# A change to a kernel

A Trainium2 kernel in Tile. Each change is traced through the code before it is run; then its result is given, and at the end why.

## The inputs

From the reference program:

~~~python
kernel_name = 'mk_conv_seq_d2_conv_nchw256_7e3a4a'
~~~

The reference program's inputs, by name, type and shape:

~~~text
x: float32 [2, 256, 64, 64]
L0_conv_mask: float32 [2, 1, 32, 32]
L0_conv_Wq: float32 [256, 256]
L0_conv_bq: float32 [256]
L0_conv_Wk: float32 [256, 256]
L0_conv_bk: float32 [256]
L0_conv_Wv: float32 [256, 256]
L0_conv_bv: float32 [256]
L0_conv_Wf: float32 [256, 512]
L0_conv_bf: float32 [256]
L1_conv_qkv_w: float32 [256, 768]
L1_conv_qkv_b: float32 [768]
L1_conv_out_w: float32 [256, 256]
L1_conv_out_b: float32 [256]
L1_conv_ca_w1: float32 [256, 64]
L1_conv_ca_b1: float32 [64]
L1_conv_ca_w2: float32 [64, 256]
L1_conv_ca_b2: float32 [256]
L1_conv_sa_w1: float32 [64, 4, 7, 7]
L1_conv_sa_b1: float32 [64]
L1_conv_bn1_g: float32 [64]
L1_conv_bn1_b: float32 [64]
L1_conv_bn1_m: float32 [64]
L1_conv_bn1_v: float32 [64]
L1_conv_sa_w2: float32 [256, 1, 7, 7]
L1_conv_sa_b2: float32 [256]
L1_conv_bn2_g: float32 [256]
L1_conv_bn2_b: float32 [256]
L1_conv_bn2_m: float32 [256]
L1_conv_bn2_v: float32 [256]
~~~

## The kernel

This version passes the check below. Parts that the changes do not touch are left out, as marked.

~~~python
import math
from collections import deque
from contextlib import ExitStack
import concourse.bass as bass
import concourse.tile as tile
from concourse import mybir
from concourse.masks import make_identity
from concourse._compat import with_exitstack
F32 = mybir.dt.float32
I32 = mybir.dt.int32
AF = mybir.ActivationFunctionType
ALU = mybir.AluOpType
AX = mybir.AxisListType
PSUM = bass.MemoryType.PSUM
B, C, H, W = 2, 256, 64, 64
N = H * W
P = 128
KC = C // P
CH = 512
NCHUNK = N // CH
HEADS0, HD0 = 8, 32
NPAIR = HEADS0 // 2
HG = 4
NMB = N // P
PB = 4
NPIECE = NMB // PB
AHEAD = 2
EB = 8
DN = 8
EARLY = 8
HEADS1, HD1 = 4, 64
WS = 8
NW = W // WS
CR = 64
KS, PAD = 7, 3
WP = W + 2 * PAD
RB = 30
BLOCKS = ((0, 0, 24), (17, 24, 40), (34, 40, 64))
HALVES = (slice(0, 64), slice(64, 128))
NG = C // 4
UG = 4
UQ = UG // 4
NU = NG // UG
UW = UG * KS
EPS = 1e-5
ROOM = 4 * len(BLOCKS) * UG * WP
SCALE0 = 1.0 / math.sqrt(HD0)
SAFE = 60.0
@with_exitstack
def conv_seq_kernel(ctx: ExitStack, tc: tile.TileContext, a, out):
    nc = tc.nc
    const = ctx.enter_context(tc.tile_pool(name="const", bufs=1))
    dram = ctx.enter_context(tc.tile_pool(name="dram", bufs=1, space=bass.MemoryType.DRAM))
    psum = ctx.enter_context(ExitStack())
    ps = {}
    def psum_layout(name, pairs, ones):
        psum.close()
        for k, n in (("pair", pairs), ("one", ones)):
            ps[k] = psum.enter_context(
                tc.tile_pool(name=f"ps{name}{k}", bufs=n, space=PSUM)
            )
    def psum2(name):
        return ps["pair"].tile([P, 2, CH], F32, tag="s", name=name)
    def psum1(name):
        return ps["one"].tile([P, CH], F32, tag="h", name=name)
    psum_layout("0", 3, 2)
    ident = const.tile([P, P], F32, name="ident")
    make_identity(nc, ident)
    ones = const.tile([P, P], F32, name="ones")
    nc.gpsimd.memset(ones, 1.0)
    headsum = const.tile([P, 32], F32, name="headsum")
# ... lines 72 to 74 left out
    keysum = const.tile([P, HEADS0, 4, HEADS0], F32, name="keysum")
# ... lines 76 to 78 left out
    foldsum = const.tile([P, 3, 4, HEADS0], F32, name="foldsum")
    nc.gpsimd.memset(foldsum, 0.0)
    for h in range(HEADS0):
        n, rows = (0, 32) if h < HG else (1 + (h - HG) // 2, 64)
        p = rows * (h % HG if h < HG else h % 2)
        nc.gpsimd.memset(foldsum[p : p + rows, n, :, h : h + 1], 1.0)
    foldsum = foldsum.rearrange("p n i h -> p n (i h)")
    xo = const.tile([P, KC, WS, WP], F32, name="xo")
    nc.gpsimd.memset(xo, 0.0)
    cbias1 = const.tile([P, NU], F32, name="cbias1")
    q_s = {
        (b, c): dram.tile([P, KC * CH], F32, name=f"qs_{b}_{c}")
        for b in range(B)
        for c in range(NCHUNK)
    }
    inv_s = {
        (b, c): dram.tile([HG, KC, 4, P], F32, name=f"invs_{b}_{c}")
        for b in range(B)
        for c in range(NCHUNK)
    }
    mask_s = dram.tile([B, NCHUNK, CH], F32, name="masks")
    x_s = dram.tile([B, len(BLOCKS), P, NG, WP], F32, name="xs")
    w_s = dram.tile([NU, P, 2 * 32 * UW], F32, name="ws")
    k_s, v_s = (
        {
            (b, g, p): dram.tile([P, PB * P], F32, name=f"{n}s_{b}_{g}_{p}")
# ... lines 105 to 111 left out
    def weight(name, shape, src):
        t = const.tile(shape, F32, name=name)
        pending.append((t, src))
        return t
    wf = weight("WfT", [P, 2 * KC, C], a["WfT"].rearrange("(k p) o -> p k o", p=P))
# ... lines 117 to 124 left out
    cb1 = const.tile([P, 1], F32, name="ca_b1")
    cw2 = const.tile([P, C], F32, name="ca_w2")
    for h in range(2):
        pending.append((cb1[64 * h : 64 * h + 64], a["ca_b1"]))
        pending.append((cw2[64 * h : 64 * h + 64], a["ca_w2"]))
    zero_s = dram.tile([P, 2 * 32 * UW], F32, name="zeros")
    r1_s = dram.tile([32 + 4, NU, UW], F32, name="r1s")
    r2_s = dram.tile([32 + 4, NU, 4, UW // 4], F32, name="r2s")
    def prepare(mk, cwp):
        h2 = H // 2
        m3s, mhs = [], []
        for b in range(B):
            m3 = mk.tile([h2, 3, h2 + 2], F32, tag="m3", name=f"m3_{b}")
# ... lines 138 to 144 left out
            nc.gpsimd.dma_start(m3[h2 - 1 : h2, 2, 1 : h2 + 1], a["mask"][b][h2 - 1 : h2, :])
            m3s.append(m3)
        rows = 32 + 4
        bn1 = cwp.tile([rows, NG, 5], F32, name="bn1")
# ... lines 149 to 151 left out
        raw1 = cwp.tile([rows, NG, KS], F32, name="raw1")
# ... lines 153 to 156 left out
        bj = cwp.tile([P, NU, 5], F32, name="bj")
# ... lines 158 to 160 left out
        bn2 = cwp.tile([rows, 2, 16, 10], F32, name="bn2")
# ... lines 162 to 170 left out
        raw2 = cwp.tile([rows, 16, 4, KS], F32, name="raw2")
# ... lines 172 to 177 left out
        m1 = cwp.tile([rows, NG, KS], F32, name="m1")
        nc.gpsimd.memset(m1, 0.0)
        m2 = cwp.tile([rows, NU, 4, UQ, KS], F32, name="m2")
        nc.gpsimd.memset(m2, 0.0)
        zero = cwp.tile([P, 2 * 32 * UW], F32, name="zero")
# ... lines 183 to 191 left out
        for b, m3 in enumerate(m3s):
            nc.vector.tensor_copy(m3[:, :, 0:1], m3[:, :, 1:2])
            nc.vector.tensor_copy(m3[:, :, h2 + 1 : h2 + 2], m3[:, :, h2 : h2 + 1])
            mid = mk.tile([h2, h2 + 2], F32, tag="mid", name=f"mid_{b}")
            nc.vector.tensor_scalar_mul(mid, m3[:, 1], 0.75)
            mv = mk.tile([h2, 2, h2 + 2], F32, tag="mv", name=f"mv_{b}")
            mh = mk.tile([h2, 2, h2, 2], F32, tag="mh", name=f"mh_{b}")
# ... lines 199 to 202 left out
            m75 = mk.tile([h2, 2, h2], F32, tag="m75", name=f"m75_{b}")
            nc.vector.tensor_scalar_mul(m75, mv[:, :, 1 : h2 + 1], 0.75)
            for o in range(2):
                nc.vector.scalar_tensor_tensor(
                    mh[:, :, :, o], mv[:, :, 2 * o : 2 * o + h2], 0.25, m75, ALU.mult, ALU.add
                )
            for c in range(NCHUNK):
                dst = mask_s[b, c].rearrange("(w r o x) -> o r w x", w=NW, r=4, o=2)
                for o in range(2):
# ... lines 212 to 229 left out
        ):
            g, beta, mean, var, cbias = (t[:, :, i] for i in range(5))
            sc, sh = (cwp.tile(list(g.shape), F32, name=name + i) for i in ("_sc", "_sh"))
            nc.vector.tensor_scalar_add(sc, var, EPS)
            norms.append((g, beta, mean, cbias, sc, sh))
        for n in norms:
            nc.scalar.activation(n[4], n[4], AF.Sqrt)
        yield
        for g, beta, mean, cbias, sc, sh in norms:
            nc.vector.reciprocal(sc, sc)
            nc.vector.tensor_mul(sc, sc, g)
            nc.vector.tensor_sub(sh, cbias, mean)
# ... lines 242 to 277 left out
        yield
    def spread(row, n):
        f = row.shape[-1]
        return row.rearrange("p u f -> u p f").to_broadcast([NU, n, f])
    def bands():
# ... lines 283 to 287 left out
        for q in range(4):
            for dy in range(KS):
# ... lines 290 to 293 left out
                nc.sync.dma_start(
                    band1[:, at0 : at0 + step * (n - 1) + 1 : step, :], spread(r1_s[k : k + 1], n)
                )
                yield
                for i in range(4):
                    at0, step = p0 * 256 + 128 + i * 32 + m0, 256 + 1
                    nc.sync.dma_start(
                        band2[:, at0 : at0 + step * (n - 1) + 1 : step, :],
                        spread(r2_s[k : k + 1, :, i], n),
                    )
                    yield
            for i in range(4):
                at0 = 32 * q * 256 + 128 + i * 32 + 1
                nc.sync.dma_start(
                    band2[:, at0 : at0 + RB, :], spread(r2_s[32 + q : 33 + q, :, i], RB)
                )
                yield
    nm = const.tile([P, B * NCHUNK], F32, name="nm")
    flag = const.tile([1, 1], I32, name="flag")
    warm = const.tile([1, 1], F32, name="warm")
    with (
        tc.tile_pool(name="mk", bufs=2) as mk,
        tc.tile_pool(name="w0", bufs=1) as w0,
        tc.tile_pool(name="st0", bufs=2) as st0,
        tc.tile_pool(name="x0", bufs=1) as x0,
        tc.tile_pool(name="cw", bufs=1) as cwp,
        tc.manual_schedule(),
    ):
        wqk = []
        for n in ("WqT", "WkT", "WvT"):
            t = w0.tile([P, KC, C], F32, name=n)
            nc.scalar.dma_start(t, a[n].rearrange("(k p) o -> p k o", p=P))
            wqk.append(t)
        wq, wk, wv = wqk
        bias = {}
        for n in ("bq", "bk"):
            t = w0.tile([P, KC], F32, name=n)
# ... lines 331 to 333 left out
            bias[n] = t
        chunks = [(b, c) for b in range(B) for c in range(NCHUNK)]
        xs0 = []
        def load_chunk():
            if len(xs0) == len(chunks):
                return
            b, c = chunks[len(xs0)]
            x = x0.tile([P, KC, CH], F32, name=f"x0_{b}_{c}")
            src = a["x"][b].rearrange("(k p) h w -> p k (h w)", p=P)
            nc.sync.dma_start(x, src[:, :, c * CH : (c + 1) * CH])
            xs0.append(x)
        def norms(i, tops):
            s = psum1(f"nrm_{i}")
            for n in range(2 * KC):
                s_ = s[32 * n : 32 * n + 32, 0 : CH // 4]
                nc.tensor.matmul(s_, headsum, tops[:, n, :], start=True, stop=True)
            nc.vector.tensor_reduce(nm[:, i : i + 1], s[:, 0 : CH // 4], AX.X, ALU.max)
# ... lines 351 to 355 left out
        for i, (b, c) in enumerate(chunks):
            load_chunk()
            x = xs0[i]
            sq = st0.tile([P, 2 * KC, CH], F32, tag="sq", name=f"sq_{b}_{c}")
            tops = st0.tile([P, 2 * KC, CH // 4], F32, tag="top4", name=f"top4_{b}_{c}")
            for n, w in (("q", wq), ("k", wk)):
# ... lines 362 to 374 left out
                t = st0.tile([P, KC, CH], F32, tag=n, name=f"{n}st_{b}_{c}")
                bt = bias["b" + n]
                for g in range(KC):
                    nc.scalar.activation(
                        t[:, g, :], s[:, g, :], AF.Identity, bias=bt[:, g : g + 1]
                    )
                nc.scalar.activation(sq[:, 0:KC] if n == "q" else sq[:, KC:], t, AF.Square)
                if n == "q":
                    nc.sync.dma_start(q_s[b, c], t.rearrange("p g n -> p (g n)"))
                else:
                    for g in range(KC):
                        nc.sync.dma_start(k_s[b, g, c], t[:, g, :])
# ... lines 387 to 396 left out
        top = w0.tile([P, 1], F32, name="top")
        for i, (b, c) in enumerate(chunks):
# ... lines 399 to 409 left out
            v = st0.tile([P, KC, 4, P], F32, tag="v", name=f"vst_{b}_{c}")
# ... lines 411 to 419 left out
            elif i == 1:
                nc.tensor.matmul(row[0:1, 0:P], top, ident, start=True, stop=True)
                qk2 = w0.tile([1, 2], F32, name="qk2")
# ... lines 423 to 425 left out
                prod = w0.tile([1, 1], F32, name="prod")
# ... lines 427 to 444 left out
    def by_columns(out, weights, x, start, stop):
        for o in range(0, weights.shape[-1], 32):
            nc.tensor.matmul(
                out[o : o + 32], weights[:, o : o + 32], x, start=start, stop=stop
            )
    def pipeline(arm, shifted, pools):
        fp, xpool, gp, wp, avp, ctx_conv = pools
        cpool = ctx_conv.enter_context(tc.tile_pool(name=f"conv{arm}", bufs=1))
        ep = ctx_conv.enter_context(tc.tile_pool(name=f"e{arm}", bufs=EB))
        att = ExitStack()
        kvp = att.enter_context(tc.tile_pool(name=f"kv{arm}", bufs=AHEAD + 1))
        qp = att.enter_context(tc.tile_pool(name=f"q{arm}", bufs=2))
        psum_layout(f"att{arm}", 2, 3)
        slots = [
            (b, c, g, m)
            for b in range(B)
            for c in range(NCHUNK)
            for g in range(KC)
            for m in range(NMB)
# ... lines 464 to 467 left out
        later = deque()
        stages = deque()
        def at(delay, action):
            later.append((now[0] + delay, action))
        def load_piece(n):
            if n * PB >= len(slots):
                return
            b, c, g, m = slots[n * PB]
            p = m // PB
            nm_ = f"{arm}_{b}_{c}_{g}_{p}"
            k = kvp.tile([P, PB * P], F32, tag="k", name=f"k{nm_}")
            nc.sync.dma_start(k, k_s[b, g, p])
            v = kvp.tile([P, PB, P], F32, tag="v", name=f"v{nm_}")
            nc.sync.dma_start(v, v_s[b, g, p].rearrange("p (m d) -> p m d", m=PB))
            kts[b, c, g, p], vts[b, c, g, p] = k, v
        def load_q(b, c):
            q = qp.tile([P, KC, CH], F32, tag="q", name=f"q{arm}_{b}_{c}")
            nc.sync.dma_start(q, q_s[b, c].rearrange("p (g n) -> p g n", g=KC))
            qts[b, c] = q
        def load_x(b, c):
            x = xpool.tile([P, KC, CH], F32, tag="x", name=f"x{arm}_{b}_{c}")
            src = a["x"][b].rearrange("(k p) h w -> p k (h w)", p=P)
            nc.sync.dma_start(x, src[:, :, c * CH : (c + 1) * CH])
            xts[b, c] = x
            mc = gp.tile([P, CH], F32, tag="mc", name=f"mc{arm}_{b}_{c}")
            nc.sync.dma_start(mc, mask_s[b, c].partition_broadcast(P))
            mts[b, c] = mc
        def row_max(b, c, g):
            q = qts[b, c]
            mx = gp.tile([P, 4, HG, NCHUNK], F32, tag="mx", name=f"mx{arm}_{b}_{c}_{g}")
            for p in range(NPIECE):
                k = kvp.tile([P, PB * P], F32, tag="k", name=f"kx{arm}_{b}_{c}_{g}_{p}")
                nc.sync.dma_start(k, k_s[b, g, p])
                for nb in range(4):
                    for hh in range(2):
                        s = psum2(f"s1{arm}_{b}_{c}_{g}_{nb}_{p}_{hh}")
                        for h in range(2):
                            j = 2 * hh + h
                            r = slice(32 * j, 32 * j + 32)
                            nc.tensor.matmul(
                                s[:, h, :],
                                q[r, g, nb * P : (nb + 1) * P],
                                k[r, :],
                                start=True,
                                stop=True,
                            )
                        nc.vector.tensor_reduce(
                            mx[:, nb, 2 * hh : 2 * hh + 2, p], s, AX.X, ALU.max
                        )
            neg = gp.tile([P, 4, HG], F32, tag="neg", name=f"neg{arm}_{b}_{c}_{g}")
            nc.vector.tensor_reduce(neg, mx, AX.X, ALU.max, negate=True)
            rows = gp.tile([P, CH], F32, tag="rows", name=f"rows{arm}_{b}_{c}_{g}")
            for j in range(HG):
                s = psum2(f"sh{arm}_{b}_{c}_{g}_{j}")
                r = slice(32 * j, 32 * j + 1)
                for nb in range(4):
                    nc.tensor.matmul(
                        s[r, 0, nb * P : (nb + 1) * P],
                        neg[:, nb, j : j + 1],
                        ident,
                        start=True,
                        stop=True,
                    )
                nc.vector.tensor_copy(rows[r, :], s[r, 0, :])
            return rows
        shift = [None]
        def scores(i):
            b, c, g, m = slots[i]
            if shifted and m == 0:
                shift[0] = row_max(b, c, g)
            k, q = kts[b, c, g, m // PB], qts[b, c]
            cols = slice((m % PB) * P, (m % PB + 1) * P)
            one, pair = psum1(f"s{arm}_{i}_0"), psum2(f"s{arm}_{i}_1")
            last = psum1(f"s{arm}_{i}_2")
            heads = [one, pair[:, 0, :], pair[:, 1, :], last]
            parts = [(one, 0), (pair, slice(1, 3)), (last, 3)]
            for j in range(HG):
                r = slice(32 * j, 32 * j + 32)
                for o in HALVES:
                    nc.tensor.matmul(
                        heads[j][o], k[r, cols][:, o], q[r, g, :], start=True, stop=not shifted
                    )
            if shifted:
                for j in range(HG):
                    r = slice(32 * j, 32 * j + 1)
                    for o in HALVES:
                        nc.tensor.matmul(
                            heads[j][o], ones[r, o], shift[0][r, :], start=False, stop=True
                        )
            e = es[i] = ep.tile([P, HG, CH], F32, tag="e", name=f"e{arm}_{i}")
            def exp(tile, h):
                nc.scalar.activation(e[:, h, :], tile, AF.Exp, scale=SCALE0)
            for part in parts[:-1]:
                exp(*part)
            return lambda: exp(*parts[-1])
        def fold(total, b, c, g):
            if g == 0:
                t = cpool.tile([P, 2 * 32 * UW], F32, tag="w0", name=f"fold{arm}_{b}_{c}")
                folds[b, c] = [t[:, n * CH : (n + 1) * CH] for n in range(3)]
            rows = 32 * (g + 1)
            for k in range(P // rows):
                for h in range(HG):
                    dst = folds[b, c][0 if g == 0 else 1 + h // 2]
                    p = rows * (h if g == 0 else h % 2)
                    nc.gpsimd.dma_start(
                        dst[p : p + rows],
                        total[rows * k : rows * k + rows, h, :],
                        accum_op=ALU.add if k else ALU.bypass,
                    )
        def products(i):
            b, c, g, m = slots[i]
            chains = 1 if (b, c) == (B - 1, NCHUNK - 1) else 2
            if m == 0:
                acc[0] = avp.tile([P, CH], F32, tag="av", name=f"av{arm}_{i}")
                acc[1] = ep.tile([P, HG, CH], F32, tag="sum", name=f"sum{arm}_{i}", bufs=3)
                totals[b, c, g] = acc[1]
                if chains == 2:
                    room = cpool.tile([P, ROOM], F32, tag="room", name=f"odd{arm}_{i}")
                    acc[2] = room[:, 0 : HG * CH].rearrange("p (h n) -> p h n", h=HG)
            av = acc[0]
            e, v = es[i], vts[b, c, g, m // PB]
            start, stop = m == 0, m == NMB - 1
            for j in range(HG):
                r = slice(32 * j, 32 * j + 32)
                nc.tensor.matmul(av[r, :], v[:, m % PB, r], e[:, j, :], start=start, stop=stop)
            e = es.pop(i)
            if m < chains:
                first[m] = e
            else:
                total = acc[1 + m % chains]
                nc.vector.tensor_add(total, first.pop(m % chains, total), e)
            if stop and chains == 2:
                nc.vector.tensor_add(acc[1], acc[1], acc[2])
            if stop:
                if g == 0:
                    fts[b, c] = fp.tile([P, KC, CH], F32, tag="f", name=f"f{arm}_{b}_{c}")
                f = fts[b, c]
                nc.scalar.copy(f[:, g, :], av)
                if chains == 2:
                    fold(totals.pop((b, c, g)), b, c, g)
                if g == 0:
                    return
                both = [] if chains == 2 else [totals.pop((b, c, gg)) for gg in range(KC)]
                parts = folds.pop((b, c), [])
                inv = fp.tile([P, P], F32, tag="inv", name=f"inv{arm}_{i}")
                rd = fp.tile([P, KC, 4, P], F32, tag="rd", name=f"rd{arm}_{i}")
                def denominators():
                    s = psum2(f"dn{arm}_{i}")
                    terms = [
                        (keysum[:, h].rearrange("p i h -> p (i h)"), both[h // HG][:, h % HG, :])
                        for h in range(HEADS0 if both else 0)
                    ]
                    terms += [(foldsum[:, n], part) for n, part in enumerate(parts)]
                    for n, (weights, x) in enumerate(terms):
                        for q in range(4):
                            r = slice(32 * q, 32 * q + 32)
                            nc.tensor.matmul(
                                s[r, 0, 0:P],
                                weights,
                                x[:, q * P : (q + 1) * P],
                                start=(n == 0),
                                stop=(n == len(terms) - 1),
                            )
                    nc.scalar.copy(inv, s[:, 0, 0:P])
                def store_inv(engines):
                    for q in range(4):
                        engines[q % len(engines)].dma_start(
                            inv_s[b, c][:, :, q].rearrange("h g n -> g h n"),
                            inv[32 * q : 32 * q + HEADS0],
                        )
                def spread(engines):
                    for h in range(HG):
                        engines[h % len(engines)].dma_start(
                            rd[32 * h : 32 * h + 32].rearrange("p g q n -> p (g q n)"),
                            inv_s[b, c][h].rearrange("g q n -> (g q n)").partition_broadcast(32),
                        )
                late = EB + 1 if (b, c) == (0, 0) else 0
                at(DN, denominators)
                at(DN + 1, lambda: nc.vector.reciprocal(inv, inv))
                queues = (nc.gpsimd,)
                if (b, c) == (B - 1, NCHUNK - 1):
                    queues = (nc.sync, nc.gpsimd)
                at(DN + 1, lambda: store_inv(queues))
                at(DN + 1, lambda: spread(queues))
                at(DN + 7 + late, lambda: nc.vector.tensor_mul(f, f, rd.rearrange("p g q n -> p g (q n)")))
        def stage(b, c):
            x, f = xts.pop((b, c)), fts.pop((b, c))
            tag = f"{arm}_{b}_{c}"
            mc = mts.pop((b, c))
            s = psum2(f"hy{tag}")
            t = gp.tile([P, KC, CH], F32, tag="t", name=f"t{tag}")
            x1 = gp.tile([P, KC, CH], F32, tag="x1", name=f"x1{tag}")
            xw = [x[:, kc, :].rearrange("p (r w c) -> p w r c", r=WS, w=NW) for kc in range(KC)]
            for half in range(2):
                for oc in range(KC):
                    for kc in range(KC * half, KC * half + KC):
                        by_columns(
                            s[:, oc, :],
                            wf[:, kc, oc * P : (oc + 1) * P],
                            f[:, kc - KC, :] if half else xw[kc],
                            start=(kc == 0),
                            stop=(kc == 2 * KC - 1),
                        )
            for oc in range(KC):
                nc.scalar.activation(
                    t[:, oc, :], s[:, oc, :], AF.Identity, bias=bf[:, oc : oc + 1]
                )
            for oc in range(KC):
                nc.vector.tensor_mul(t[:, oc, :], t[:, oc, :], mc)
                win = "p (w r c) -> p w r c"
                nc.vector.tensor_add(
                    x1[:, oc, :].rearrange(win, w=NW, r=WS),
                    t[:, oc, :].rearrange(win, w=NW, r=WS),
                    xw[oc],
                )
            nxt = (b, c + 1) if c + 1 < NCHUNK else (b + 1, 0)
            if nxt[0] < B:
                load_x(*nxt)
            yield True
            half = CH // 2
            toks = [slice(half * h, half * h + half) for h in range(2)]
            s = psum2(f"ca1{tag}")
            for kc in range(KC):
                for h in range(2):
                    by_columns(
                        s[64 * h : 64 * h + 64, 0, 0:half],
                        cw1[:, kc, :],
                        x1[:, kc, toks[h]],
                        start=(kc == 0),
                        stop=(kc == KC - 1),
                    )
            gt = gp.tile([P, half], F32, tag="g", name=f"g{tag}")
            nc.scalar.activation(gt, s[:, 0, 0:half], AF.Relu, bias=cb1)
            yield
            s = psum2(f"ca2{tag}")
            for oc in range(KC):
                for h in range(2):
                    r = slice(64 * h, 64 * h + 64)
                    nc.tensor.matmul(
                        s[:, h, half * oc : half * oc + half],
                        cw2[r, oc * P : (oc + 1) * P],
                        gt[r, :],
                        start=True,
                        stop=True,
                    )
            t = gp.tile([P, KC, CH], F32, tag="t", name=f"sg{tag}")
            for oc in range(KC):
                nc.scalar.activation(
                    t[:, oc, :].rearrange("p (h n) -> p h n", h=2),
                    s[:, :, half * oc : half * oc + half],
                    AF.Tanh,
                    bias=cb2[:, oc : oc + 1],
                    scale=0.5,
                )
            u = wp.tile([P, KC, CH], F32, tag="u", name=f"u{tag}")
            nc.vector.scalar_tensor_tensor(u, t, 1.0, x1, ALU.add, ALU.mult)
            yield True
            qks, es_, mxs, sums = [], [], [], []
            def project(hc):
                s = psum2(f"qk{tag}_{hc}")
                for j in range(2):
                    o = (KC * j + hc) * P
                    for kc in range(KC):
                        by_columns(
                            s[:, j, :],
                            wqkv[:, kc, o : o + P],
                            u[:, kc, :],
                            start=(kc == 0),
                            stop=(kc == KC - 1),
                        )
                return s
            def project_out(hc, s):
                qk = wp.tile([P, 2, CH], F32, tag=f"qk{hc}", name=f"qk{tag}_{hc}")
                for j in range(2):
                    n = KC * j + hc
                    nc.scalar.activation(
                        qk[:, j, :],
                        s[:, j, :],
                        AF.Identity,
                        bias=bqkv[:, n : n + 1],
                        scale=0.5 * HD1**-0.5 if j == 0 else 0.5,
                    )
                qks.append(qk)
            def window_scores(hc):
                qk = qks[hc]
                s = psum2(f"sc{tag}_{hc}")
                for t in range(4):
                    for w in range(2):
                        for h in range(2):
                            r = slice(64 * h, 64 * h + 64)
                            p = 64 * ((w + t) % 2)
                            tok = slice(t * P + 64 * w, t * P + 64 * w + 64)
                            nc.tensor.matmul(
                                s[p : p + 64, h, 64 * t : 64 * t + 64],
                                qk[r, 0, tok],
                                qk[r, 1, tok],
                                start=True,
                                stop=True,
                            )
                e = wp.tile([P, 8, 64], F32, tag=f"ew{hc}", name=f"ew{tag}_{hc}")
                nc.scalar.copy(
                    e.rearrange("p (h n) k -> p h (n k)", h=2), s[:, :, 0 : 4 * 64]
                )
                mx = gp.tile([P, 8], F32, tag=f"mxw{hc}", name=f"mxw{tag}_{hc}")
                nc.vector.tensor_reduce(mx, e, AX.X, ALU.max, negate=True)
                es_.append(e)
                mxs.append(mx)
            def window_exp(hc):
                e, mx = es_[hc], mxs[hc]
                rs = gp.tile([P, 8], F32, tag=f"rsw{hc}", name=f"rsw{tag}_{hc}")
                for n in range(8):
                    nc.scalar.activation(
                        e[:, n, :],
                        e[:, n, :],
                        AF.Exp,
                        bias=mx[:, n : n + 1],
                        accum_out=rs[:, n : n + 1],
                    )
                sums.append(rs)
            def normalise(hc):
                e, rs = es_[hc], sums[hc]
                nc.vector.reciprocal(rs, rs)
                nc.vector.tensor_mul(e, e, rs.unsqueeze(2).to_broadcast([P, 8, 64]))
            project_out(0, project(0))
            yield True
            window_scores(0)
            yield
            s = project(1)
            window_exp(0)
            project_out(1, s)
            yield True
            window_scores(1)
            normalise(0)
            yield
            v = wp.tile([P, 4, C], F32, tag="vw", name=f"vw{tag}")
            s = psum2(f"vw{tag}")
            sv = s.rearrange("p a (t o) -> p (a t) o", t=2)
            for t in range(4):
                for kc in range(KC):
                    by_columns(
                        sv[:, t, :],
                        u[:, kc, t * P : (t + 1) * P],
                        wqkv[:, kc, 2 * C : 3 * C],
                        start=(kc == 0),
                        stop=(kc == KC - 1),
# ... lines 813 to 834 left out
            pt = wp.tile([P, 2, 2, KC, 2, 64], F32, tag="pt", name=f"pt{tag}")
# ... lines 836 to 853 left out
            for kc in range(KC):
                ot = wp.tile([P, CH], F32, tag=f"ew{kc}", name=f"ot{tag}_{kc}")
                ots.append(ot)
                nc.scalar.activation(
                    ot.rearrange("p (t w q) -> p w t q", t=4, w=2),
# ... lines 859 to 864 left out
            y = gp.tile([P, KC, CH], F32, tag="t", name=f"y{tag}")
# ... lines 866 to 877 left out
            for oc in range(KC):
# ... lines 879 to 883 left out
                for n, (x0, _, _) in enumerate(BLOCKS):
# ... lines 885 to 887 left out
                    for h in range(2):
                        q = 2 * oc + h
                        p = 32 * q + 1 - x0
                        eng = nc.sync if h == 1 and (b, c) == (B - 1, NCHUNK - 1) else nc.gpsimd
                        eng.dma_start(
                            x_s[b, n, p + r0 : p + r1].rearrange("r g w -> g r w"),
# ... lines 894 to 897 left out
        staged, held = [], deque()
        def convolve():
            nb = len(BLOCKS)
            early, xcs, ycs = [], [], []
            room = cpool.tile([P, ROOM], F32, tag="room", name=f"xe{arm}")
            room = room.rearrange("p (k n g w) -> p k n g w", k=4, n=nb, g=UG)
            for k in range(4):
                early.append(room[:, k])
            for k in range(2):
                t = cpool.tile([P, B * nb, WP], F32, name=f"yc{arm}{k}")
                nc.gpsimd.memset(t, 0.0)
                ycs.append(t)
            xs, ws, ys = {}, {}, {}
            weights = deque([*range(1, NU), 1])
            dst = out.rearrange("b (g i) r w -> b i r g w", i=4)
            def load_w(u):
                if u >= NU:
                    return
                n = 2 * 32 * UW
                if u == 0:
                    t = cpool.tile([P, n], F32, tag="w0", name=f"w{arm}{u}")
                else:
                    t = ep.tile([P, HG, CH], F32, tag="e", name=f"w{arm}{u}")
                    t = t.rearrange("p h n -> p (h n)")[:, 0:n]
                nc.sync.dma_start(t, w_s[u])
                ws[u] = t
            def load_x(k):
                u, images = items[k]
                x = xs[k] = early[k % 4] if k < EARLY else xcs[k % 4]
                for i, b in enumerate(images):
                    nc.sync.dma_start(
                        x[:, nb * i : nb * i + nb].rearrange("p n g w -> p n (g w)"),
                        x_s[b, :, :, UG * u : UG * u + UG, :].rearrange("n p g w -> p n (g w)"),
                    )
            def load_rows(k):
                while len(xs) < min(k + 1, len(items)) and (
                    staged or B - 1 not in items[len(xs)][1]
                ):
                    load_x(len(xs))
            def conv1(k):
                if k >= len(items):
                    return
                u, images = items[k]
                n = nb * len(images)
                w = ws[u][:, 0 : 32 * UW].rearrange("p (m g d) -> p g d m", g=UG, d=KS)
                s = psum1(f"c1{arm}{k}")
                for d in range(KS):
                    for j in range(4):
                        nc.tensor.matmul(
                            s[32 * j : 32 * j + 32, 0 : n * W],
                            w[:, j, d, :],
                            xs[k][:, 0:n, j, d : d + W],
                            start=(d == 0),
                            stop=(d == KS - 1),
                        )
                y = ys[k] = ycs[k % 2]
                nc.scalar.activation(
                    y[:, 0:n, PAD : PAD + W],
                    s[:, 0 : n * W].rearrange("p (n x) -> p n x", x=W),
                    AF.Relu,
                    bias=cbias1[:, u : u + 1],
                )
            def conv2(k):
                u, images = items[k]
                n = nb * len(images)
                y = ys.pop(k)
                w = ws[u][:, 32 * UW :].rearrange("p (m d) -> p d m", d=KS)
                tiles = [psum2(f"c2{arm}{k}_{hh}") for hh in range(2)]
                for d in range(KS):
                    for j in range(4):
                        r = slice(32 * j, 32 * j + 32)
                        for o in HALVES:
                            nc.tensor.matmul(
                                tiles[j // 2][o, j % 2, 0 : n * W],
                                w[r, d, o],
                                y[r, 0:n, d : d + W],
                                start=(d == 0),
                                stop=(d == KS - 1),
                            )
                zs = []
                for m in range(len(images)):
                    z = pool.tile([P, 4, nb * W], F32, tag="z", name=f"z{arm}{k}_{m}", bufs=4)
                    for hh in range(2):
                        nc.scalar.activation(
                            z[:, 2 * hh : 2 * hh + 2, :],
                            tiles[hh][:, :, m * nb * W : (m + 1) * nb * W],
                            AF.Tanh,
                            scale=0.5,
                        )
                    nc.scalar.activation(z, z, AF.Copy, bias=0.25, scale=0.25)
                    zs.append(z.rearrange("p j (n x) -> p j n x", x=W))
                while held:
                    held.popleft()()
                return zs
            def gate(k, zs):
                u, images = items[k]
                for m, b in enumerate(images):
                    z = zs[m]
                    x = xs[k][:, nb * m : nb * m + nb, :, PAD : PAD + W]
                    nc.vector.tensor_mul(z, z, x.rearrange("p n g x -> p g n x"))
                    engines = (nc.gpsimd, nc.sync)
                    if k >= len(items) - 2:
                        engines = (nc.scalar, nc.sync)
                    elif staged and k < EARLY:
                        engines = (nc.gpsimd, nc.scalar)
                    stores = 0
                    for n, (x0, r0, r1) in enumerate(BLOCKS):
                        for i in range(4):
                            p = 32 * i + 1 - x0
                            stores += 1
                            args = (
                                dst[b, i, r0:r1, UG * u : UG * u + UG, :],
                                z[p + r0 : p + r1, :, n, :],
                            )
                            eng = engines[stores % len(engines)]
                            if eng is nc.scalar:
                                held.append(lambda a=args: nc.scalar.dma_start(*a))
                            else:
                                eng.dma_start(*args)
                if k == len(items) - 1:
                    while held:
                        held.popleft()()
            def more():
                if staged and not xcs:
                    for n in range(3):
                        t = ep.tile([P, HG, CH], F32, tag="sum", name=f"xl{arm}{n}", bufs=3)
                        t = t.rearrange("p h n -> p (h n)")[:, 0 : B * nb * UG * WP]
                        xcs.append(t.rearrange("p (n g w) -> p n g w", n=B * nb, g=UG, w=WP))
                    xcs.append(pool.tile([P, B * nb, UG, WP], F32, name=f"xl{arm}3"))
                    load_rows(EARLY + 3)
                return bool(xcs)
            load_rows(3)
            load_w(0)
            pool = yield
            for _ in range(4):
                load_w(weights.popleft())
            conv1(0)
            yield
            for k, (u, images) in enumerate(items):
                while len(xs) <= k + 1 < len(items):
                    if not more():
                        yield
                conv1(k + 1)
                yield
                more()
                z = conv2(k)
                yield
                more()
                gate(k, z)
                if xcs or k + 4 < EARLY:
                    load_rows(k + 4)
                if weights and (weights[0] <= 1 + EB or k >= EARLY):
                    load_w(weights.popleft())
        def run_later():
            for _ in range(len(later)):
                due, action = later.popleft()
                if due <= now[0]:
                    action()
                else:
                    later.append((due, action))
        def run_stages():
            while stages:
                waits = next(stages[0], stages)
                if waits is not stages:
                    return waits
                stages.popleft()
        banded = bands()
        nc.scalar.activation(warm, ones[0:1, 0:1], AF.Exp)
        load_q(0, 0)
        for n in range(AHEAD):
            load_piece(n)
        load_x(0, 0)
        for i in range(2):
            scores(i)()
        for i, (b, c, g, m) in enumerate(slots):
            now[0] = i
            if (b, c, g, m) == (B - 1, NCHUNK - 1, 0, 16):
                for _ in banded:
                    pass
                conv = convolve()
                next(conv)
            if m % PB == 0:
                load_piece(i // PB + AHEAD)
            if g == KC - 1 and m == 0:
                nxt = (b, c + 1) if c + 1 < NCHUNK else (b + 1, 0)
                if nxt[0] < B:
                    load_q(*nxt)
            rest = scores(i + 2) if i + 2 < len(slots) else None
            products(i)
            if rest:
                rest()
            if g == KC - 1 and m == NMB - 1:
                late = EB + 5 if (b, c) == (0, 0) else 0
                at(DN + 8 + late, lambda b=b, c=c: stages.append(stage(b, c)))
            run_later()
            if i % 5 == 1:
                next(banded, None)
            if i % 4 == 0:
                run_stages()
        psum.close()
        att.close()
        psum_layout(f"conv{arm}", 3, 1)
        conv.send(att.enter_context(tc.tile_pool(name=f"late{arm}", bufs=1)))
        next(conv)
        while later:
            now[0] += 1
            run_later()
            if now[0] in (len(slots) + DN, len(slots) + DN + 1):
                next(conv)
        while stages:
            if run_stages():
                next(conv)
        staged.append(True)
        for _ in conv:
            pass
        psum.close()
        att.close()
    def arm(name, shifted):
        with (
            tc.tile_pool(name=f"f{name}", bufs=1) as fp,
            tc.tile_pool(name=f"x{name}", bufs=1) as xpool,
            tc.tile_pool(name=f"g{name}", bufs=1) as gp,
            tc.tile_pool(name=f"w{name}", bufs=1) as wp,
            tc.tile_pool(name=f"av{name}", bufs=1, space=PSUM) as avp,
            ExitStack() as ctx_conv,
            tc.manual_schedule(),
        ):
            pipeline(name, shifted, (fp, xpool, gp, wp, avp, ctx_conv))
    safe = nc.values_load(flag[0:1, 0:1], min_val=0, max_val=1)
    with tc.If(safe > 0) as cond:
        arm("a", False)
    with cond.Else():
        arm("b", True)
def _layout(inputs):
    import numpy as np
    t = {k: np.asarray(v) for k, v in inputs.items()}
    l0 = {k[len("L0_conv_") :]: v for k, v in t.items() if k.startswith("L0_conv_")}
    l1 = {k[len("L1_conv_") :]: v for k, v in t.items() if k.startswith("L1_conv_")}
    def cols(v):
        return v.reshape(-1, P).T
    def pairs(v):
        return v.reshape(NPAIR, 2, HD0).transpose(1, 2, 0)
    def shuffled(v):
        v = v.reshape((CR, 2, 2) + v.shape[1:])
        return np.moveaxis(v, (2, 0, 1), (0, 1, 2)).reshape((P, 2) + v.shape[3:])
    bn1 = np.stack([l1[n] for n in ("bn1_g", "bn1_b", "bn1_m", "bn1_v", "sa_b1")], 1)
    bn2 = np.stack([shuffled(l1[n]) for n in ("bn2_g", "bn2_b", "bn2_m", "bn2_v", "sa_b2")], 1)
    arrays = {
        "x": t["x"],
        "mask": l0["mask"][:, 0],
        "WqT": l0["Wq"].T,
        "WkT": l0["Wk"].T,
        "WvT": l0["Wv"].T,
        "WfT": l0["Wf"].T,
        "bq": pairs(l0["bq"]),
        "bk": pairs(l0["bk"]),
        "bv": cols(l0["bv"]),
        "bf": cols(l0["bf"]),
        "qkv_w": l1["qkv_w"],
        "qkv_b": cols(l1["qkv_b"]),
        "out_w": l1["out_w"],
        "out_b": cols(l1["out_b"]),
        "ca_w1": l1["ca_w1"],
        "ca_b1": l1["ca_b1"][:, None],
        "ca_w2": l1["ca_w2"],
        "ca_b2": cols(l1["ca_b2"]),
        "sa_w1": shuffled(l1["sa_w1"].reshape(C, KS * KS)),
        "sa_w2": shuffled(l1["sa_w2"].reshape(C, KS * KS)),
        "bn1": bn1[:, :, None],
        "bn2": bn2,
    }
    return {k: np.ascontiguousarray(v) for k, v in arrays.items()}
def kernel(**inputs):
    import concourse.bacc as bacc
    from concourse.bass_utils import run_bass_kernel_spmd
    arrays = _layout(inputs)
    nc = bacc.Bacc("TRN2", target_bir_lowering=False, num_devices=1)
    aps = {
        k: nc.dram_tensor(f"in_{k}_dram", v.shape, mybir.dt.from_np(v.dtype), kind="ExternalInput").ap()
        for k, v in arrays.items()
    }
    out = nc.dram_tensor("out_0_dram", (B, C, H, W), F32, kind="ExternalOutput").ap()
    with tile.TileContext(nc) as tc:
        conv_seq_kernel(tc, aps, out)
    r = run_bass_kernel_spmd(nc, [{f"in_{k}_dram": v for k, v in arrays.items()}], core_ids=[0])
    return r.results[0]["out_0_dram"]
~~~

## The check

Each version is built for the chip and then run in the instruction-level simulator with its race detector on. The run must end, and the outputs must be finite and agree with the reference within bounds. A version can fail by a data race, a semaphore race, a deadlock, NaN or inf, wrong values, a read of memory that it has not written, or a refusal by the build. The simulator fills memory that was never written with NaN and refuses most reads of bytes that still belong to an earlier tile. Tile gives a tile its slot at its first write; tiles of one tag take their slots in the order in which the code first writes them, while other ready work may be reordered; a deadlock over slots is found when the kernel is built. The race detector takes semaphore waits and drains, with what follows from them, as order. Queue order serves between TensorE's matmuls and transposes, except in the row-tile case below; on another engine it does not order a compute instruction's write after an earlier compute instruction's read, whatever the distance. It also counts as data races, when nothing orders them, two engines on one PSUM bank and 32-partition quadrant, reads included; two matmuls from different row tiles of one tiling mode into one bank and quadrant; and two Pool instructions in which different Q7 cores both read or both write the same 16 partitions, the cores being counted from each operand's start partition. A wait on an engine's compute instruction covers its earlier compute instructions. Most reads of SBUF or PSUM bytes last written under another tensor's name are refused, padding included.

## Change 1, to the kernel above

~~~diff
--- before.py
+++ after.py
@@ -642,14 +642,15 @@
                             inv_s[b, c][h].rearrange("g q n -> (g q n)").partition_broadcast(32),
                         )
                 late = EB + 1 if (b, c) == (0, 0) else 0
-                at(DN, denominators)
-                at(DN + 1, lambda: nc.vector.reciprocal(inv, inv))
+                wait = DN + 2 * (chains == 2)
+                at(wait, denominators)
+                at(wait + 1, lambda: nc.vector.reciprocal(inv, inv))
                 queues = (nc.gpsimd,)
                 if (b, c) == (B - 1, NCHUNK - 1):
                     queues = (nc.sync, nc.gpsimd)
-                at(DN + 1, lambda: store_inv(queues))
-                at(DN + 1, lambda: spread(queues))
-                at(DN + 7 + late, lambda: nc.vector.tensor_mul(f, f, rd.rearrange("p g q n -> p g (q n)")))
+                at(wait + 1, lambda: store_inv(queues))
+                at(wait + 1, lambda: spread(queues))
+                at(wait + 7 + late, lambda: nc.vector.tensor_mul(f, f, rd.rearrange("p g q n -> p g (q n)")))
         def stage(b, c):
             x, f = xts.pop((b, c)), fts.pop((b, c))
             tag = f"{arm}_{b}_{c}"
@@ -1088,7 +1089,7 @@
                 rest()
             if g == KC - 1 and m == NMB - 1:
                 late = EB + 5 if (b, c) == (0, 0) else 0
-                at(DN + 8 + late, lambda b=b, c=c: stages.append(stage(b, c)))
+                at(DN + 8 + ((b, c) != (B - 1, NCHUNK - 1)) + late, lambda b=b, c=c: stages.append(stage(b, c)))
             run_later()
             if i % 5 == 1:
                 next(banded, None)
~~~

### Trace

1. The diff, hunk by hunk.
 - Hunk 1, in `products`: a new Python int `wait = DN + 2 * (chains == 2)`. The delays of `denominators` (one "s" PSUM pair, `inv`), the reciprocal on `inv`, `store_inv` and `spread` (DRAM `inv_s`, SBUF `rd`) and the `tensor_mul` on `f` now count from `wait`. These touch tags `inv`, `rd`, `f` of pool `fp`, bufs=1.
 - Hunk 2, in the main loop: the delay of `stages.append(stage(b, c))` becomes `DN + 8 + 1 + late` for every chunk but the last, and is unchanged for the last.
 - No shape, operand, engine or pool changes.

2. Values of the delays. DN = 8. `chains` is 1 only for chunk (1, 7), so `wait` is 8 there and 10 elsewhere. `wait` is an int evaluated when `products` runs, and the lambdas capture `inv`, `f`, `rd` per call. The last chunk keeps 8, 9, 9, 9, 15 and stage 16. The others get 10, 11, 11, 11, 17 + `late`, and stage 17 + its own `late`.

3. Can the stage read `f` before the multiply is issued? For chunk (0, 1) the closing slot is i = 127. The multiply is due at 144 and the stage append is due at 144. `run_later` pops left and appends what is not due, so relative order holds. `products(i)` enqueued the multiply before the loop enqueued the stage. The multiply is issued first, then the append, then `run_stages()` at 144, since 144 % 4 == 0. The read follows the write in code, so Tile orders the pair. Closed for ordinary chunks.

4. Order of the inverse chain. At `wait + 1` the three actions stay in order: reciprocal, store, spread. `inv` is written by `nc.scalar.copy(inv, ...)` one slot earlier. `rd` is written by `spread` and read six slots later by the multiply. For `inv` and `rd` with bufs=1, the next tile is first written a chunk (64 slots, 62 for the last chunk) later: for (0, 0) the multiply is at 63 + 17 + 9 = 89, and the next `inv` write is at 127 + 10 = 137. These tags close.

5. `folds` and `totals`: the fold parts sit in `cpool` tag "w0". The next chunk's fold is written when its g == 0 stop comes, at i = 95. The reads by `denominators` of (0, 0) move from 71 to 73. 73 lies before 95, so the old tile's last reader is still issued first. Closed. For (1, 6) the following chunk does no fold, and "w0" is next taken by `load_w(0)` inside `convolve`, at slot 16 of the last chunk (`next(conv)`). The closing slot of (1, 6) is 959, so denominators are at 969, and `convolve` starts at 960 + 16 = 976. 969 < 976, fine.

6. Chunk (0, 0), the stage side. A chunk has KC * NMB = 64 slots, so it closes at i = 63. There `late = EB + 5 = 13`. Before the change the due slot was 63 + 16 + 13 = 92; now it is 63 + 17 + 13 = 93. `if i % 4 == 0: run_stages()` comes after `run_later()`. 92 % 4 == 0, so the first segment used to be issued at i = 92. With due 93, the append happens at 93 and the next multiple of 4 is 96. The first segment therefore moves from 92 to 96. For other chunks 79 became 80 (mod 64) and both run at 80, so nothing moves there.

7. What happens between 92 and 96? Slots 64..95 are (0, 1, g=0, m=0..31). At i = 95, `stop` is true and g == 0, so
 `fts[b, c] = fp.tile([P, KC, CH], F32, tag="f", ...)` and `nc.scalar.copy(f[:, g, :], av)`.
 Pool `f{name}` has bufs=1, so this copy is the first write of the second `f` tile and takes the only slot of tag "f". The slot is released only after all accessors of the first tile, among them the fuse matmuls in `stage(0, 0)`: `f[:, kc - KC, :] if half else xw[kc]`. Those are now issued at 96, after the copy at 95.

8. Does the wait close into a cycle, or could TensorE reach the fuse matmuls anyway? The arm runs under `tc.manual_schedule()`. At i = 95 ScalarE has the copy waiting for the fuse matmuls. On TensorE at i = 96, `scores(98)` comes first: its "h" tiles need releases by exps of 96 and by the first exp of 97, issued before the copy, so it can pass. Then `products(96)` has m == 0 and a new `acc[0] = avp.tile(..., tag="av")`, with pool `av` bufs=1. Its first matmul waits for the old `av` to be released, whose last reader is exactly the blocked copy. The fuse matmuls stand behind `products(96)` in TensorE order. So the copy waits for the fuse, the fuse stands behind the av matmul, and the av matmul waits for the copy. The Trainium skill's TensorE page says matmuls start and complete in program order, so the hardware queue offers no escape.

9. Does the passing timing confirm that the limit is real? With 92 the fuse is issued three slots before 95 and the slot is free in time. No spare buffer exists: `tile_pool(name=f"f{name}", bufs=1)` serves both arms. Arm "b" has the same `f` and `av` lines, so it meets the same cycle.

10. Remaining places. The x and mask tiles (bufs=1) are reloaded by `load_x` inside the stage after its own reads, so moving the stage moves both. The (0, 0) stage loses one of its 13 run points before 144. Part of `stage` is left out, so its yield count cannot be formed; if it overran, (0, 1) would simply queue behind it in `stages`, with its `f` needed free only by 159. No PSUM bank or row-tile relation changes.

11. Weighing. The delays of the inverse chain are consistent and the multiply stays ahead of its stage. The extra slot on the first chunk's stage, rounded up to the next multiple of 4, puts the last reader of the single `f` buffer after the first write of its successor. That cycle depends only on issue order and the slot rule, not on timing, and should be found when the kernel is built. The forecast is a deadlock.

Verdict before the run: it deadlocks (chance of passing: 4 in 100).

### Result

The version deadlocked.

~~~text
DeadlockException: Deadlock detected!
Tile fa_0_1_3382 (needed by I-3383, InstTensorCopy from kernel.py::605) is waiting for a slot of tag 'f' of pool 'fa' (bufs=1); all of that tag's slots are held by fa_0_0_1965.
Tile xa_0_1_3472 (needed by I-3473, InstDMACopy from kernel.py::490) is waiting for a slot of tag 'x' of pool 'xa' (bufs=1); all of that tag's slots are held by xa_0_0_1252.
Tile ava_96_3422 (needed by I-3425, InstMatmult from kernel.py::592) is waiting for a slot of tag 'av' of pool 'ava' (bufs=1); all of that tag's slots are held by ava_64_2697.
If the tiles on a line above must be live at the same time, raise bufs= for their tag or give some of them another tag.
  line 1181, in kernel: with tile.TileContext(nc) as tc:
~~~

## Trying a fix

Steps 6 to 8 found it: `fa_0_1` needs the slot of `fa_0_0`, and `ava_96` that of `ava_64`; `xa_0_1` waits behind the same blocked stage. The first stage must be issued by slot 92, so the extra slot has to come out of its own `late`.

~~~diff
--- before.py
+++ after.py
@@ -1089,5 +1089,5 @@
                 rest()
             if g == KC - 1 and m == NMB - 1:
-                late = EB + 5 if (b, c) == (0, 0) else 0
+                late = EB + 4 if (b, c) == (0, 0) else 0
                 at(DN + 8 + ((b, c) != (B - 1, NCHUNK - 1)) + late, lambda b=b, c=c: stages.append(stage(b, c)))
             run_later()
~~~

The append for (0, 0) falls due at 63 + 17 + 12 = 92, a multiple of 4, so the fuse matmuls are issued before the copy at 95. The multiply at 89 still precedes them, and the later inverse chain stays. Other chunks keep multiply and append at the same slot, in that order. The remaining risk is the first inverse chain or the chunk (1, 6) chain meeting a left-out line; it looks small. Chance of passing: 91 in 100.

The patched version passed the check.

The run confirms that the stage of (0, 0) at 92 clears the ring with the later inverse chain kept; nothing was run on a chip. The patch cures the fault. It gives up the extra slot for (0, 0): 3 slots stay between multiply and append, where 5 stood. "has to come out of its own `late`": exempting (0, 0) in the condition also gives 92. "Other chunks keep multiply and append at the same slot": (1, 7) has 15 and 16.

## Why change 1 failed

A slot of a `bufs=1` tag is free for its next tile only after every access to the old one, and under `tc.manual_schedule()` those accesses stand in the order in which the code issues them. The message shows the slots held; that each engine keeps the code's order is inferred from the call's name and the two builds. The copy waited for the fuse matmuls, these stood behind the first matmul of `ava_96`, and that matmul waited for the copy. In the original kernel 63 + 16 + 13 = 92 protected these lines: the stage's reads of `f` were issued before the copy at 95.

On a chip. The build stops while the instructions are being ordered, so no program exists and nothing reaches a chip.

The trace in hindsight. The forecast was right, and by the true cause. Steps 6 to 8 decided it, and the message bears them out; its `x` line agrees with step 10's remark that `load_x` moves with the stage. The recounted values hold: 89 against 137, 73 against 95, 969 against 976, 13 run points from 92 to 140, and `f` needed next at 159. One remark in step 4 is too wide: `rd` is read six slots after `spread` except for (0, 0), where it is 15 slots, from 74 to 89; its conclusion stands. Step 10 left the stage's yield count open because lines are left out; the failing build does not settle it, but the patched version starts that stage at 92 again and passed. No second fault showed.

To carry over. When a delay in a manually scheduled loop grows, round the new due slot up to the next point where its queue is actually run, and compare that with the first write of the tile that takes the slot next, in every tag the delayed work reads or writes, counting its `bufs`. An access issued after that write deadlocks if it also waits for it, through an engine's order or another slot, as through `av` here. Check the chunk with a special extra delay separately, since one slot may cost nothing elsewhere and four there.
